# A change to a kernel

A Trainium2 kernel in raw Bass. Each change is traced through the code before it is run; then its result is given, and at the end why.

## The inputs

From the reference program:

~~~python
kernel_name = 'mk_adaln_d1_jaxref_r8_88c12a'
_drawn_inputs = setup_inputs
def setup_inputs(seed: int=0):
    np.random.seed(seed)
    _w = jnp.asarray
    def _L0_attn_setup():
        import math
        import jax, jax.numpy as jnp
        import numpy as np
        B, T, D = (2, 256, 256)
        NH, NKV = (32, 8)
        HD = D // NH
        key = jax.random.key(seed)
        kx, kq, kk, kv, ko = jax.random.split(key, 5)
        s = 1.0 / math.sqrt(D)
        return {'x': jax.random.normal(kx, (B, T, D), dtype=jnp.float32), 'wq': jax.random.normal(kq, (D, NH * HD), dtype=jnp.float32) * s, 'wk': jax.random.normal(kk, (D, NKV * HD), dtype=jnp.float32) * s, 'wv': jax.random.normal(kv, (D, NKV * HD), dtype=jnp.float32) * s, 'wo': jax.random.normal(ko, (NH * HD, D), dtype=jnp.float32) * s}
    _L0_attn_in = _L0_attn_setup()
    def _L0_ffn_setup():
        import jax, jax.numpy as jnp
        import numpy as np
        TOP_K = 4
        key = jax.random.key(seed)
        ks = jax.random.split(key, 8)
        B, S, D, E, H, HS = (2, 256, 256, 16, 128, 512)
        scaled = lambda k, shape, fan: jax.random.normal(k, shape, jnp.float32) * fan ** (-0.5)
        return {'x': jax.random.normal(ks[0], (B, S, D), jnp.float32), 'w_router': scaled(ks[1], (D, E), D), 'we1': scaled(ks[2], (E, D, H), D), 'we3': scaled(ks[3], (E, D, H), D), 'we2': scaled(ks[4], (E, H, D), H), 'ws1': scaled(ks[5], (D, HS), D), 'ws3': scaled(ks[6], (D, HS), D), 'ws2': scaled(ks[7], (HS, D), HS)}
    _L0_ffn_in = _L0_ffn_setup()
    _L0_c = _w((lambda *s: np.random.randn(*s).astype(np.float32) * 0.05)(2, 256))
    _L0_wmod = _w((lambda *s: np.random.randn(*s).astype(np.float32) * 0.05)(256, 6 * 256) * 256 ** (-0.5))
    _d = {'L0_attn_x': _L0_attn_in['x'], 'L0_attn_wq': _L0_attn_in['wq'], 'L0_attn_wk': _L0_attn_in['wk'], 'L0_attn_wv': _L0_attn_in['wv'], 'L0_attn_wo': _L0_attn_in['wo'], 'L0_ffn_w_router': _L0_ffn_in['w_router'], 'L0_ffn_we1': _L0_ffn_in['we1'], 'L0_ffn_we3': _L0_ffn_in['we3'], 'L0_ffn_we2': _L0_ffn_in['we2'], 'L0_ffn_ws1': _L0_ffn_in['ws1'], 'L0_ffn_ws3': _L0_ffn_in['ws3'], 'L0_ffn_ws2': _L0_ffn_in['ws2'], 'L0_c': _L0_c, 'L0_wmod': _L0_wmod}
    _x0 = _d['L0_attn_x']
    _d['L0_attn_x'] = jax.random.normal(jax.random.fold_in(jax.random.key(seed), 1), (2, 1024, 256), dtype=_x0.dtype)
    del _x0
    return _d
def setup_inputs(seed=0):
    import zlib
    import numpy as np
    out = dict(_drawn_inputs(seed))
    spreads = {}
    factors = {}
    for name, (base, spread) in spreads.items():
        noise = np.random.default_rng([zlib.crc32(name.encode()), seed]).standard_normal(out[name].shape)
        drawn = base * np.exp(spread * noise) if base else spread * noise
        out[name] = jnp.asarray(drawn.astype(out[name].dtype))
    for name, factor in factors.items():
        out[name] = (out[name] * factor).astype(out[name].dtype)
    return out
~~~

## The kernel

This version passes the check below. Parts that the changes do not touch are left out, as marked.

~~~python
import math
from contextlib import ExitStack
import concourse.bass as bass
from concourse import mybir
F32 = mybir.dt.float32
F32R = mybir.dt.float32r
U32 = mybir.dt.uint32
ALU = mybir.AluOpType
ACT = mybir.ActivationFunctionType
AX = mybir.AxisListType
P = 128
B, T, D = 2, 1024, 256
NH, NKV, HD = 32, 8, 8
REP = NH // NKV
DC = D // P
TT = 512
TJ = TT // P
NT = B * T // P
NPASS = B * T // TT
GROUPS = B * NKV
TC = T // P
E, H, HS, TOPK = 16, 128, 512, 4
NS = HS // H
TILES = T * TOPK // P + E - 1
NTILE = B * TILES
ROUTES = TC * TOPK
WCOLS = DC * 2 * H + D
W13 = DC * 2 * H
# ... lines 29 to 31 left out
PROD = 4 * HD
# ... lines 33 to 59 left out
SLOT_ORDER = [(s, k) for s in range(NSTEP) for k in range(3 if (s, 2) in DIFF_AT else 2)]
# ... lines 61 to 65 left out
NBUF = 3
LAG = 2
VB = 2 * (HD + 1)
# ... lines 69 to 76 left out
def block_kernel(nc, x_in, wq_in, wk_in, wv_in, wo_in, wr_in, we1_in, we3_in, we2_in,
# ... lines 78 to 84 left out
    with whole:
        def sb(stack, name, shape, dt):
            return stack.enter_context(nc.sbuf_tensor(name, shape, dt))
        def sem(name):
            return whole.enter_context(nc.semaphore(name))
        psum = whole.enter_context(nc.psum_tensor("psum", [P, 8, 512], F32))
        bank = [psum[:, i, :] for i in range(8)]
# ... lines 92 to 97 left out
        w_hi = sb(whole, "w_hi", [P, NS, WCOLS], F32R)
        w_lo = sb(whole, "w_lo", [P, NS, WCOLS], F32R)
# ... lines 100 to 139 left out
        def square_roots(act, b, ready, done):
            tiles = slice(b * TC, (b + 1) * TC)
            act.wait_ge(ready, b + 1)
            act.activation(sd[:, tiles], sd[:, tiles], ACT.Sqrt).then_inc(done, 1)
# ... lines 144 to 151 left out
        class Routing:
# ... lines 153 to 168 left out
            def logits(self, dve, link, psum_logits):
                link(dve.tensor_reduce(out=self.lmax, in_=psum_logits, axis=AX.X, op=ALU.max))
                dve.tensor_tensor(out=self.lg, in0=psum_logits, in1=self.lmax.unsqueeze(2).to_broadcast([P, TC, E]),
                                  op=ALU.subtract).then_inc(lg_ready, 1)
# ... lines 173 to 222 left out
            def places(self, dve, link):
# ... lines 224 to 227 left out
                dve.tensor_copy(posi[:, self.b], self.at).then_inc(pos_ready, 1)
# ... lines 229 to 244 left out
        KX, KU, KD, KY = 0, T, T + TT, 2 * T
        KM, KROW = KY + TT, KY + T
        qs, km = [None] * NBUF, [None] * NBUF
# ... lines 248 to 254 left out
        before = sb(attn, "before", [P, P], F32)
# ... lines 256 to 277 left out
        l_sb = y_sb[:, 1, 0:T // 4]
        y_t = [h_t[:], v_aug[:, 0:2 * DC * TT].rearrange("p (a c t) -> p a c t", a=2, c=DC)]
# ... lines 280 to 285 left out
        route_0 = wmod_sb[:].rearrange("p c n -> p (c n)")[:, 2 * WCOLS:4 * WCOLS]
        route = [Routing(b, route_0) for b in range(B)]
        w_raw = wmod_sb[:].rearrange("p c n -> p (c n)")[:, 0:2 * WCOLS].rearrange("p (k n) -> p k n", k=2)
# ... lines 289 to 318 left out
        DIAG = [s for s, (half, blocks, _) in enumerate(STEPS) if blocks[0] >= half * (TC // 2)]
# ... lines 320 to 324 left out
        var2, sqrt2, xn2_done = sem("var2_ready"), sem("sqrt2_done"), sem("xn2_done")
        resid, xt2_full, xt2_read = sem("residual_done"), sem("xt2_full"), sem("xt2_read")
        h2_dve, h2_act, hi_dve, hi_act, h2_lo_s, h2_lo1_s = [sem(n) for n in (
            "h2_by_dve", "h2_by_act", "h2_high_by_dve", "h2_high_by_act", "h2_low_done", "h2_low1_done")]
# ... lines 329 to 335 stand in the diff
            for m in range(DC):
                src = y_dram[b * NKV + 4 * m:b * NKV + 4 * m + 4].rearrange("g (h r) t -> g h r t", r=32)
                eng.dma_start(y_t[b][:, n % 2, m, :], src[:, :, at:at + HD, :]).then_inc(y_in[n], 16)
# ... lines 339 to 348 left out
        def recips_in(eng, n):
            toks = slice(n % 2 * TT, (n % 2 + 1) * TT)
            for m in range(DC):
                src = r_dram[0, 16 * m:16 * m + 16, toks].unsqueeze(1).to_broadcast([16, HD, TT])
                eng.dma_start(r_t[:, n, m, :], src).then_inc(y_in[n], 16)
        def load_expert(eng, raw, w1, w3, w2, loaded):
            cols = raw[:, 0:W13].rearrange("p (c w h) -> p c w h", c=DC, w=2)
            eng.dma_start(cols[:, :, 0, :], w1.rearrange("(c p) h -> p c h", p=P)).then_inc(loaded, 16)
            eng.dma_start(cols[:, :, 1, :], w3.rearrange("(c p) h -> p c h", p=P)).then_inc(loaded, 16)
            eng.dma_start(raw[:, W13:WCOLS], w2).then_inc(loaded, 16)
        def load_stacks(eng, group, hp):
            buf, at = group % NBUF, 64 * hp
            for a in range(2):
                rows = slice(at + a * 2 * HD, at + (a + 1) * 2 * HD)
                eng.dma_start(qs[buf][rows].bitcast(F32), q_dram[hp, group]).then_inc(stack_in[buf], 16)
            if group >= NBUF:
                eng.dma_start(qs[buf][at + PROD:at + STACK].bitcast(F32).rearrange("p h (n k) -> p (h n) k", k=P),
                              before[at + PROD:at + STACK, :].unsqueeze(1).to_broadcast([2, REP // 2 * TC, P])).then_inc(stack_in[buf], 16)
            load_keys(eng, group, hp, km, slice(KX, KD), stack_in[buf])
        def load_keys(eng, group, hp, tile, cols, loaded):
            buf = group % NBUF
            for a in range(2):
                at = 64 * hp + a * 2 * HD
                k_rows = k_dram[group * HD:(group + 1) * HD, a:a + 1, cols].to_broadcast([HD, 2, cols.stop - cols.start])
                to = slice(0, T) if tile is ks else cols
                eng.dma_start(tile[buf][at:at + 2 * HD, to].bitcast(F32), k_rows).then_inc(loaded, 16)
        def q_parts_out(eng, n, m):
            b, half = (n - 1) // 2, (n - 1) % 2
            toks, gs = slice(half * TT, (half + 1) * TT), slice(b * NKV, (b + 1) * NKV)
# ... lines 378 to 380 left out
        def turned_x(pe, n):
# ... lines 382 to 387 left out
            for c in range(DC):
                if n == 2:
                    pe.wait_ge(xt2_read, c + 1)
                for j in range(TJ):
                    last = pe.transpose(bank[T_BANKS[n - 1][c]][:, j * P:(j + 1) * P],
                                        xn2[(n - 1) // 2][:, half, j, c * P:(c + 1) * P], ident[:])
                last.then_inc(xt2_full, 1)
        def router(pe, n):
# ... lines 396 to 403 left out
            for j in range(TJ):
                tile = (n - 1) * TJ + j
                for c in range(DC):
                    last = pe.matmul(to[:, tile % TC * E:(tile % TC + 1) * E], h2[:, half, c, j * P:(j + 1) * P], wr_sb[:, c, :],
                                     start=(c == 0), stop=(c == DC - 1))
            last.then_inc(lg_full, 1)
# ... lines 410 to 421 left out
        def spread_sums(dve, half):
            dve.wait_ge(y_in[2 + half], 32)
            for m in range(DC):
                dve.wait_ge(spread, DC * half + m + 1)
                dve.tensor_tensor(out=y_t[1][:, half, m, :], in0=y_t[1][:, half, m, :], in1=bank[LATE_BANKS[half] + m][:],
                                  op=ALU.mult).then_inc(yn_dve, 1)
        def residual(dve, link, n):
            tiles, at = slice((n - 1) * TJ, n * TJ), LATE_BANKS[n - 3]
            dve.wait_ge(att_full, n + 2)
            dve.tensor_tensor(out=x_sb[:, tiles, :], in0=x_sb[:, tiles, :],
                              in1=psum[:, at:at + 2, :].rearrange("p a (c d) -> p (a c) d", c=2),
# ... lines 433 to 435 left out
        def output(pe, n):
# ... lines 437 to 439 left out
            for j in range(TJ):
                for m in range(DC):
                    last = pe.matmul(bank[LATE_BANKS[n - 3] + j // 2][:, (j % 2) * D:(j % 2 + 1) * D],
                                     y_t[1][:, n - 3, m, j * P:(j + 1) * P], wo_gated[1][:, m, :],
                                     start=(m == 0), stop=(m == DC - 1))
            last.then_inc(att_full, 1)
        def reciprocals(pe, n, m):
# ... lines 447 to 450 left out
            for q in range(4):
                last = pe.matmul(bank[LATE_BANKS[half] + m][:, q * P:(q + 1) * P], pick[:, q, m].rearrange("p c d -> p (c d)"),
                                 l_late[:, half, :], start=True, stop=True)
            last.then_inc(spread, 1)
# ... lines 455 to 463 stand in the diff
                n = 0
# ... lines 465 to 471 stand in the diff
        def late_reciprocals(dve, half):
            dve.wait_ge(l32_in[half], 16)
            dve.reciprocal(l_late[:, half, :], l_late[:, half, :]).then_inc(r32_done, 1)
# ... lines 475 to 480 left out
        def banks_of(group, s, slot):
            first = 2 * ((len(SLOT_ORDER) * group + SLOT_ORDER.index((s, slot))) % 2)
            return slice(first, first + 2)
# ... lines 484 to 487 left out
        with nc.Block() as block:
            @block.sync
            def _(sp):
                def x_load(q):
                    sp.dma_start(x_sb[:, q * TJ:(q + 1) * TJ, :], x_view[:, q * TJ:(q + 1) * TJ, :]).then_inc(x_s[q], 16)
                def wmod_load(first, n, loaded):
                    cols = slice(first * D, (first + n) * D)
# ... lines 495 to 506 left out
                def qk_parts_out(n):
                    b, half = (n - 1) // 2, (n - 1) % 2
                    sp.wait_ge(lo_done, QKV * (n - 1) + 1)
                    for to, at, width in K_OUT[half]:
                        sp.dma_start(k_dram[b * NKV * HD:(b + 1) * NKV * HD, :, to:to + width],
                                     k_parts[:, half, :, at:at + width]).then_inc(qk_out[n - 1], 16)
                    for m in range(DC if n > 2 else 1):
                        q_parts_out(sp, n, m)
                def differences_out(b):
                    sp.wait_ge(diff_made, 5 * (b + 1))
                    sp.dma_start(k_dram[b * NKV * HD:(b + 1) * NKV * HD, :, KD:KD + TT], d_parts).then_inc(diff_out, 16)
# ... lines 518 to 522 left out
                def late_keys(group):
                    for hp in range(2):
                        load_keys(sp, group, hp, km, slice(KD, KM), ky_in[group % NBUF])
# ... lines 526 to 544 left out
                def rows_in(group):
# ... lines 546 to 552 left out
                    for hp in range(2):
                        at = 64 * hp + PROD
# ... lines 555 to 612 left out
            def _(pool):
# ... lines 614 to 648 left out
                def differences(b):
# ... lines 650 to 652 left out
                    pool.tensor_tensor(out=d_parts[:, 0, :], in0=k_parts[:, 1, 0, :], in1=k_parts[:, 0, 0, :],
                                       op=ALU.subtract).then_inc(diff_made, 1)
                    pool.tensor_tensor(out=d_parts[:, 1, :], in0=k_parts[:, 1, 1, :], in1=k_parts[:, 0, 1, :],
                                       op=ALU.subtract).then_inc(diff_made, 1)
# ... lines 657 to 662 left out
                    pool.tensor_tensor(out=d_parts[:, 1, :].bitcast(F32R), in0=d_parts[:, 1, :], in1=d_parts[:, 0, :],
                                       op=ALU.subtract).then_inc(diff_made, 1)
                for b in range(B):
                    differences(b)
                def split_rows(group):
# ... lines 668 to 672 left out
                    pool.tensor_tensor(out=neg_parts[:, 1, :].bitcast(F32R), in0=neg_max_t[:], in1=neg_parts[:, 0, :],
                                       op=ALU.subtract).then_inc(split, 1)
# ... lines 675 to 687 left out
                for group in range(GROUPS):
                    for s, (half, blocks, _) in enumerate(STEPS):
                        for k in AMONG.get(s, ()) if group == GROUPS - 1 else ():
                            scatter(pool, 0, k)
                        if s in DIAG:
                            pool.wait_ge(p_full, slots(group, s))
                            n = len(blocks)
                            at = min(col for _, _, col, _ in pieces(half, blocks))
# ... lines 696 to 698 left out
                        if s == 4 and 1 <= group <= NS:
# ... lines 700 to 703 left out
                            pool.tensor_tensor(out=w_lo[:, e, :], in0=w_raw[:, e % 2, :],
                                               in1=w_hi[:, e, :].bitcast(F32), op=ALU.subtract).then_inc(lo2, 1)
# ... lines 706 to 710 left out
                        if s == 6 and 2 <= group < 2 + 4 * B:
                            b, part = (group - 2) // 4, (group - 2) % 4
                            at = slice(12 * part, min(12 * part + 12, TILES))
                            pool.dma_start(xs[b].rearrange("(a p) d -> p a d", p=P)[:, at, :],
                                           zeros.unsqueeze(1).to_broadcast([P, at.stop - at.start, D])).then_inc(zero_out, 16)
# ... lines 716 to 722 left out
                        if s == 6 and group == NKV + 3:
# ... lines 724 to 726 left out
                            for b in range(B):
                                pool.tensor_tensor(out=wo_gated[b], in0=wo_sb[:], in1=gate[:, 0, b:b + 1, :].to_broadcast([P, DC, D]),
                                                   op=ALU.mult).then_inc(wo_done, 1)
# ... lines 730 to 873 left out
            def _(pe):
                def modulation(norm, at):
                    for k in range(2 * norm, 2 * norm + 2):
                        which = MODCOLS[k]
                        for c in range(DC):
                            for kc in range(DC):
                                last = pe.matmul(bank[at][:, (k * DC + c) * B:(k * DC + c + 1) * B],
                                                 wmod_sb[:, kc, which * D + c * P:which * D + (c + 1) * P],
                                                 c_sb[:, kc, :], start=(kc == 0), stop=(kc == DC - 1))
                    last.then_inc(modc_mm, 1)
                def transposes(n):
                    half = (n - 1) % 2
                    pe.wait_ge(xn1, n)
                    for c in range(DC):
                        for j in range(TJ):
                            last = pe.transpose(bank[xt_bank(n) + c][:, j * P:(j + 1) * P],
                                                xn[:, half, j, c * P:(c + 1) * P], ident[:])
                        last.then_inc(xt_full, 1)
                def keys_of(n):
# ... lines 893 to 897 left out
                    for kc in range(DC):
                        last = pe.matmul(bank[k_bank][0:NKV * HD, :], wk_sb[:, kc, :], h_t[:, half, kc, :],
                                         start=(kc == 0), stop=(kc == DC - 1))
                    last.then_inc(k_full, 1)
                def queries_of(n, m):
# ... lines 903 to 905 left out
                    for kc in range(DC):
                        last = pe.matmul(bank[2 + m][:], wq_sb[:, kc, m::2], h_t[:, half, kc, :],
                                         start=(kc == 0), stop=(kc == DC - 1))
                    last.then_inc(q_full, 1)
                def values_of(n):
                    half = (n - 1) % 2
                    for j in range(TJ):
                        for kc in range(DC):
                            last = pe.matmul(bank[v_bank(n)][:, j * NKV * HD:(j + 1) * NKV * HD],
                                             h_t[:, half, kc, j * P:(j + 1) * P], wv_sb[:, kc, :],
                                             start=(kc == 0), stop=(kc == DC - 1))
                    last.then_inc(v_full, 1)
                def gates(g):
                    pe.wait_ge(lo_done, QKV * 3 + g + 2)
                    for b in range(B):
                        for kc in range(DC):
                            last = pe.matmul(bank[2 + g][:, b * D:(b + 1) * D], c_rep[:, kc, b, :],
                                             wmod_sb[:, kc, GATES[g] * D:(GATES[g] + 1) * D],
                                             start=(kc == 0), stop=(kc == DC - 1))
                    last.then_inc(gate_mm, 1)
# ... lines 926 to 971 left out
                def wide(n):
# ... lines 973 to 984 left out
                    for k, (hh, i) in enumerate(segments):
                        key = i * P if w == P else chunk * P
                        if not diagonal:
                            at = KU + key if key + w <= TT else KY + key
                        elif i % 4 == 0:
                            at = KX + (i + 3) * P
                        else:
                            at = (KX, KX, KY)[i % 4 - 1] + key
                        for hp in range(2):
                            rows = slice(64 * hp, 64 * hp + 64)
                            last = pe.matmul(bank[wide_bank + hp][:, k * w:(k + 1) * w], qs[buf][rows, hh, i * P:(i + 1) * P],
                                             km[buf][rows, at:at + w], start=(k == 0), stop=(k == len(segments) - 1),
                                             skip_group_check=True)
                    last.then_inc(wide_full, 1)
# ... lines 999 to 1019 left out
                def differences(group, which, first):
# ... lines 1021 to 1024 left out
                    for k, hh in enumerate(heads):
                        for hp in range(2):
                            rows = slice(64 * hp, 64 * hp + 64)
                            last = pe.matmul(bank[first + hp][:, k * w:(k + 1) * w], qs[buf][rows, hh, i * P:(i + 1) * P],
                                             km[buf][rows, KD:KD + w], start=(k == 0), stop=(k == len(heads) - 1),
                                             skip_group_check=True)
                    last.then_inc(diff_full, 1)
                def scores(group, s, slot):
                    half, blocks, n = STEPS[s]
                    buf = group % NBUF
                    first = banks_of(group, s, slot).start
# ... lines 1036 to 1046 left out
                    for k, (hh, (c, off, col, width)) in enumerate([(hh, piece) for hh in heads for piece in pieces(half, blocks)]):
                        to = width * hh if n == 1 else col
                        for hp in range(2):
                            rows = slice(64 * hp, 64 * hp + 64)
                            last = pe.matmul(bank[first + hp][:, to:to + width], ks[buf][rows, c * P:(c + 1) * P],
# ... lines 1052 to 1054 left out
                    last.then_inc(st_full, 1)
                def product(group, s):
# ... lines 1057 to 1064 left out
                    for c, off, col, width in pieces(half, blocks):
                        at = HD + 1 + (group * TC + c) * VB - half * (HD + 1)
                        for h in range(REP):
                            last = pe.matmul(bank[sum_bank][32 * h:32 * h + 32, off:TT], v_aug[:, at:at + 32],
                                             probs[(NSTEP * group + s) % (LAG + 1)][:, h, col:col + width], start=(s == 0),
                                             stop=(s == NSTEP - 1), skip_group_check=True)
                    last.then_inc(pv_done, 1)
                def output_pair(k):
# ... lines 1073 to 1077 left out
                    for i in range(2):
                        j = (2 * k + i) % TJ
                        for m in range(DC):
                            last = pe.matmul(bank[O_BANKS[k % 2]][:, i * D:(i + 1) * D], y_t[0][:, n, m, j * P:(j + 1) * P],
                                             wo_gated[0][:, m, :], start=(m == 0), stop=(m == DC - 1))
                    last.then_inc(att_full, 1)
# ... lines 1084 to 1135 left out
                product(GROUPS - 1, NSTEP - 2)
                reciprocals(pe, 3, 0)
                product(GROUPS - 1, NSTEP - 1)
# ... lines 1139 to 1144 stand in the diff
                chain.link(dve.memset(ones_at[:], 0.0))
                for hp in range(2):
                    ins = dve.memset(ones_at[64 * hp + PROD:64 * hp + STACK, :], 1.0)
                    chain.link(ins)
                for buf in range(NBUF):
                    dve.tensor_copy(ks[buf][:], ones_at[:].to_broadcast([P, T])).then_inc(ones_s, 1)
                dve.memset(max_parts[:], LEAST).then_inc(parts_set, 1)
                dve.memset(over6[:, REP, :], 0.0).then_inc(parts_set, 1)
                def modulated(norm, at):
                    cols = bank[at][:, 8 * norm:8 * norm + 8].rearrange("p (k c b) -> p b c k", k=2, c=DC)
# ... lines 1155 to 1157 left out
                def shifted(n, c):
                    b, half = (n - 1) // 2, (n - 1) % 2
                    dve.wait_ge(xt_full, DC * (n - 1) + c + 1)
                    dve.tensor_scalar(h_t[:, half, c, :], bank[xt_bank(n) + c][:], modc[:, b, 0, c, 0:1],
                                      modc[:, b, 0, c, 1:2], ALU.mult, ALU.add).then_inc(ht_dve, 1)
                def k_low(n):
                    half = (n - 1) % 2
                    dve.wait_ge(hi_done, QKV * (n - 1) + 1)
                    dve.tensor_tensor(out=k_parts[:, half, 1, :].bitcast(F32R), in0=bank[k_bank][0:NKV * HD, :],
                                      in1=k_parts[:, half, 0, :], op=ALU.subtract).then_inc(lo_done, 1)
                def q_low(n, m):
                    half = (n - 1) % 2
                    dve.wait_ge(hi_done, QKV * (n - 1) + m + 2)
                    dve.tensor_tensor(out=q_parts[half][:, 1, m, :], in0=bank[2 + m][:],
                                      in1=q_parts[half][:, 0, m, :].bitcast(F32), op=ALU.subtract).then_inc(lo_done, 1)
# ... lines 1173 to 1247 left out
                def gates(part):
# ... lines 1249 to 1255 left out
                    else:
                        dve.scalar_tensor_tensor(out=gate[:], in0=g_rows[:], scalar=0.25, in1=g_sign[:], op0=ALU.max,
                                                 op1=ALU.mult).then_inc(gate_made, 1)
# ... lines 1259 to 1269 left out
                for n in range(NPAIR * GROUPS):
# ... lines 1271 to 1277 left out
                    elif n == OUT_AT + 4:
                        variances(dve, chain.link, 0, var2)
# ... lines 1280 to 1282 left out
                deviations(dve, chain.link, 0, sqrt2)
                for n in (1, 2):
                    normal(dve, n)
                for n in (1, 2):
                    toks = slice((n - 1) * TT, n * TT)
                    for c in range(DC):
                        k = DC * (n - 1) + c + 1
                        dve.wait_ge(xt2_full, k)
                        dve.tensor_scalar(h2[:, n - 1, c, :], bank[T_BANKS[n - 1][c]][:], modc[:, 0, 1, c, 0:1],
                                          modc[:, 0, 1, c, 1:2], ALU.mult, ALU.add).then_inc(xt2_read, 1)
# ... lines 1293 to 1295 left out
                for n in (1, 2):
                    toks = slice((n - 1) * TT, n * TT)
                    dve.wait_ge(hi_dve, DC * n)
                    dve.tensor_tensor(out=h2_lo[0][:, :, toks], in0=h2[:, n - 1], in1=h2_hi[0][:, :, toks].bitcast(F32),
                                      op=ALU.subtract).then_inc(h2_lo_s, 1)
# ... lines 1301 to 1311 left out
                late_reciprocals(dve, 0)
# ... lines 1313 to 1315 left out
        pro.close()
        attn.close()
        moe = ExitStack()
# ... lines 1319 to 1325 stand in the diff
        xt, acc = [sums[:, k * 2 * D:(k + 1) * 2 * D].rearrange("p (a d) -> p a d", a=2) for k in range(2)]
        tm, gt = [sums[:, 4 * D + k * 2 * P:4 * D + (k + 1) * 2 * P].rearrange("p (a d) -> p a d", a=2) for k in range(2)]
        rows = [flat[:, k * TOPK * D:(k + 1) * TOPK * D].rearrange("p (r d) -> p r d", r=TOPK)
                for flat in (h_t[:].rearrange("p a c t -> p (a c t)"), xn[:].rearrange("p a j d -> p (a j d)")) for k in range(2)]
        w_in = sem("experts_loaded")
        ghi_done, glo_done, down_done, shared_read, shared_done = [sem(n) for n in (
            "g_high_done", "g_low_done", "down_done", "shared_read", "shared_added")]
# ... lines 1333 to 1335 left out
        t_full, t_read, u_full, t_silu, t_mult, g_full, g_read, y_full, y_copied = [sem(n) for n in (
            "tile_turned", "tile_shifted", "tile_up", "tile_silu", "tile_mult", "tile_g_turned", "tile_g_read", "tile_down", "tile_y_copied")]
        rows_in_s, begun_s, combined, o_out = [sem(f"rows_gathered_{k}") for k in range(NG)], sem("combine_begun"), sem("combined"), sem("out_written")
        X_BANKS, U_BANKS, G_BANK, Y_BANKS = (0, 1), (2, 3), 4, (6, 7)
# ... lines 1340 to 1343 left out
        FRONT, STEPS_S = NS, NPASS * NS
# ... lines 1345 to 1347 left out
        with nc.Block() as block:
            @block.sync
            def _(sp):
                for q in range(E // 4):
                    es = slice(4 * q, 4 * q + 4)
                    for w, src in enumerate((we1_in, we3_in)):
                        for c in range(DC):
                            at = c * 2 * H + w * H
                            sp.dma_start(w_all[:, es, at:at + H], src[es, c * P:(c + 1) * P, :].rearrange("e p h -> p e h")).then_inc(w_in, 16)
                    sp.dma_start(w_all[:, es, W13:WCOLS], we2_in[es].rearrange("e h d -> h e d")).then_inc(w_in, 16)
# ... lines 1358 to 1364 left out
                def store(k):
                    b, kk = k // TILES, k % TILES
                    sp.wait_ge(y_copied, k + 1)
                    sp.dma_start(ys[b][kk * P:(kk + 1) * P, :], yt[:, k % NY, :]).then_inc(y_out_s[k % NY], 16)
                for i in range(NTILE + STORE_LAG):
                    if i < NTILE:
# ... lines 1371 to 1380 left out
            def _(pool):
                def gather(b):
# ... lines 1383 to 1385 left out
                    for j in range(TC):
# ... lines 1387 to 1389 left out
                        for r in range(TOPK):
# ... lines 1391 to 1393 left out
                            elif r == 0:
                                pool.wait_ge(up1_full, FRONT + 2 + j)
                            elif r == 2:
                                pool.wait_ge(down_done, FRONT + 1 + j)
# ... lines 1398 to 1400 left out
                def scatters(*some):
                    for k in some:
                        scatter(pool, 0, k)
                scatters(6)
# ... lines 1405 to 1432 stand in the diff
                for k in range(ROUTES):
                    if k:
                        pool.wait_ge(u_full, ROUTED_AT + 4 * k // 5)
                    scatter(pool, 1, k)
                gather(0)
                gather(1)
            @block.scalar
# ... lines 1440 to 1453 stand in the diff
                        act.wait_ge(xt2_full, DC * (n - 1) + c + 1)
                        for to, done in ((h2[:, half, c, :], h2_act), (h2_hi[1][:, c, half * TT:(half + 1) * TT], hi_act)):
                            act.activation(to, bank[T_BANKS[n - 1][c]][:], ACT.Identity, scale=modc[:, 1, 1, c, 0:1],
                                           bias=modc[:, 1, 1, c, 1:2]).then_inc(done, 1)
                def shifted_rows(k):
# ... lines 1459 to 1462 left out
                    for c in range(DC):
                        last = act.activation(xt[:, k % 2, c * P:(c + 1) * P], bank[X_BANKS[k % 2]][:, c * P:(c + 1) * P], ACT.Identity,
                                              scale=modc[:, b, 1, c, 0:1], bias=modc[:, b, 1, c, 1:2])
                    last.then_inc(t_read, 1)
                def silu(k):
# ... lines 1468 to 1470 left out
                    act.activation(tm[:, k % 2, :], bank[U_BANKS[k % 2]][:, 0:P], ACT.Silu).then_inc(t_silu, 1)
                def combine_begin(n):
# ... lines 1473 to 1475 left out
                        act.wait_ge(combined, n - 1)
                    act.activation(acc[:, n % 2, :], rows[n % NG][:, 0, :], ACT.Copy, scale=wts[:, b, j, 0:1]).then_inc(begun_s, 1)
                shared_silu(0)
# ... lines 1479 to 1490 stand in the diff
                act.wait_ge(lg_ready, 2)
                act.activation(route[1].lg, route[1].lg, ACT.Exp).then_inc(lg_exp, 1)
                act.activation(tm[:, 1, 0:1], sd[:, 0:1], ACT.Silu)
                for i in range(-AHEAD_T, NTILE):
                    if i >= 0:
                        silu(i)
                    if i + AHEAD_T < NTILE:
# ... lines 1498 to 1500 left out
                for q in range(FRONT + 1, STEPS_S):
                    shared_silu(q)
                    high(q)
# ... lines 1504 to 1506 left out
            @block.tensor
            def _(pe):
# ... lines 1509 to 1527 stand in the diff
                    pe.wait_ge(x_in_s[k % NX], 16 * (k // NX + 1))
                    if k >= 2:
                        pe.wait_ge(t_read, k - 1)
                    else:
                        pe.wait_ge(silu_done, FRONT + 1)
                        pe.wait_ge(mult_done, FRONT + 1)
                    for c in range(DC):
                        last = pe.transpose(bank[X_BANKS[k % 2]][:, c * P:(c + 1) * P], xg[:, k % NX, c * P:(c + 1) * P], ident[:])
                    last.then_inc(t_full, 1)
                regs = [pe.alloc_register(f"expert{k}") for k in range(8)]
                expert = {}
                def up_rows(k):
                    if k % 4 == 0:
                        some = regs[k % 8:k % 8 + min(4, NTILE - k)]
                        pe.wait_ge(of_tile_s, 1 if k + 4 <= TILES else 2)
                        pe.reg_load(some, of_tile[0:1, k:k + len(some)])
                        for n, reg in enumerate(some):
# ... lines 1545 to 1547 left out
                    pe.wait_ge(t_read, k + 1)
                    if k >= 2:
                        pe.wait_ge(t_mult, k - 1)
                    else:
                        pe.wait_ge(shared_read, 2)
                    for c in range(DC):
                        last = pe.matmul(bank[U_BANKS[k % 2]][:, 0:2 * H], xt[:, k % 2, c * P:(c + 1) * P],
                                         w_all[:, bass.ds(expert[k], 1), c * 2 * H:(c + 1) * 2 * H].rearrange("p a n -> p (a n)"),
                                         start=(c == 0), stop=(c == DC - 1))
                    last.then_inc(u_full, 1)
# ... lines 1558 to 1564 left out
                def down_rows(k):
                    pe.wait_ge(g_read, k + 1)
                    if k >= 2:
                        pe.wait_ge(y_copied, k - 1)
                    pe.matmul(bank[Y_BANKS[k % 2]][:, 0:D], gt[:, k % 2, :],
                              w_all[:, bass.ds(expert[k], 1), W13:WCOLS].rearrange("p a n -> p (a n)"),
# ... lines 1571 to 1588 stand in the diff
                    pe.matmul(bank[Y_BANKS[1]][:, 0:P], ident[:], ident[:], start=True, stop=True)
                for i in range(-AHEAD_T, NTILE + 2):
                    if 0 <= i < NTILE:
                        up_rows(i)
                    if i + AHEAD_T < NTILE:
                        turned_rows(i + AHEAD_T)
                    if 1 <= i <= NTILE:
                        turned_g(i - 1)
                    if i >= 2:
# ... lines 1598 to 1608 stand in the diff
                chain = Chain(dve, d4, 0)
                link = chain.link
                def late_low(n):
                    toks = slice((n - 3) * TT, (n - 2) * TT)
                    dve.wait_ge(hi_act, DC * (n - 2))
                    dve.tensor_tensor(out=h2_lo[1][:, :, toks], in0=h2[:, n - 3], in1=h2_hi[1][:, :, toks].bitcast(F32),
                                      op=ALU.subtract).then_inc(h2_lo1_s, 1)
# ... lines 1616 to 1625 stand in the diff
                        dve.wait_ge(down_done, NS * (t + 1) + (half if t == NPASS - 1 else 0))
                        tiles = slice(t * TJ + 2 * half, t * TJ + 2 * half + 2)
                        if 2 * t + half:
                            dve.wait_ge(shared_done, 2 * t + half)
                        dve.tensor_tensor(out=gated, in0=bank[DOWN_BANKS[t] + half][:].rearrange("p (j d) -> p j d", j=2),
                                          in1=gate[:, 1, b:b + 1, :].to_broadcast([P, 2, D]), op=ALU.mult).then_inc(shared_read, 1)
                        dve.wait_ge(shared_read, 2 * t + half + 1)
                        dve.tensor_tensor(out=x_sb[:, tiles, :], in0=x_sb[:, tiles, :], in1=gated, op=ALU.add).then_inc(shared_done, 1)
                def product(k):
                    dve.wait_ge(t_silu, k + 1)
                    dve.tensor_tensor(out=tm[:, k % 2, :], in0=tm[:, k % 2, :], in1=bank[U_BANKS[k % 2]][:, P:2 * P],
                                      op=ALU.mult).then_inc(t_mult, 1)
# ... lines 1638 to 1642 left out
                def products_out(k):
# ... lines 1644 to 1646 left out
                    dve.tensor_tensor(out=yt[:, k % NY, :], in0=bank[Y_BANKS[k % 2]][:, 0:D], in1=gate[:, 1, k // TILES, :],
                                      op=ALU.mult).then_inc(y_copied, 1)
                def combine_part(n, part):
# ... lines 1650 to 1653 left out
                    if part < TOPK - 1:
                        link(dve.scalar_tensor_tensor(out=a, in0=rows[n % NG][:, part + 1, :], scalar=wts[:, b, j, part + 1:part + 2], in1=a,
                                                      op0=ALU.mult, op1=ALU.add))
                    else:
                        dve.tensor_tensor(out=x_sb[:, n, :], in0=x_sb[:, n, :], in1=a, op=ALU.add).then_inc(combined, 1)
# ... lines 1659 to 1678 stand in the diff
                late_low(3)
                late_low(4)
                shared_mult(FRONT)
                low(FRONT)
# ... lines 1683 to 1685 left out
                for i in range(NTILE + 2):
                    if i < NTILE:
                        product(i)
                    if 1 <= i <= NTILE:
# ... lines 1690 to 1712 left out
                for q in range(FRONT + 1, STEPS_S):
                    shared_mult(q)
                    low(q)
                    if q in (2 * NS, 3 * NS):
                        shared_sum(q // NS - 1)
# ... lines 1718 to 1721 left out
        moe.close()
# ... lines 1723 to 1742 left out
~~~

## The check

Each version is built for the chip and then run in the instruction-level simulator with its race detector on. The run must end, and the outputs must be finite and agree with the reference within bounds. A version can fail by a data race, a semaphore race, a deadlock, NaN or inf, wrong values, a read of memory that it has not written, or a refusal by the build. The simulator fills memory that was never written with NaN and refuses most reads of bytes that still belong to an earlier tile. The race detector takes semaphore waits and drains, with what follows from them, as order. Queue order serves between TensorE's matmuls and transposes, except in the row-tile case below; on another engine it does not order a compute instruction's write after an earlier compute instruction's read, whatever the distance. It also counts as data races, when nothing orders them, two engines on one PSUM bank and 32-partition quadrant, reads included; two matmuls from different row tiles of one tiling mode into one bank and quadrant; and two Pool instructions in which different Q7 cores both read or both write the same 16 partitions, the cores being counted from each operand's start partition. A wait on an engine's compute instruction covers its earlier compute instructions. Most reads of SBUF or PSUM bytes last written under another tensor's name are refused, padding included.

## Change 1, to the kernel above

~~~diff
--- before.py
+++ after.py
@@ -329,7 +329,13 @@
         lg_full = sem("logits_full")
         lg_banks = 6, 5
         O_BANKS, LATE_BANKS, T_BANKS = (4, 5), (4, 6), ((4, 5), (4, 5), (4, 5), (6, 7))
-        UP_BANKS, DOWN_BANKS = (0, 1), (2, 2, 4, 6)
+        DOWN_BANKS = (2, 2, 4, 6)
+        def up_bank(q):
+            if q == 1 or q > 2 * NS + 1 and q % 2:
+                return 2
+            return 6 if q > NS and q % 2 else 0
+        def used_before(q):
+            return max([p for p in range(q) if up_bank(p) == up_bank(q)], default=-1)
         up1_full, up3_full, silu_done, mult_done = sem("up1_full"), sem("up3_full"), sem("silu_done"), sem("mult_done")
         def sums_in(eng, n):
             b, at = n // 2, n % 2 * (HD + 1)
@@ -455,9 +461,9 @@
         def up(pe, q):
             b, at, e = q // (2 * NS), q // NS % 2 * TT, q % NS
             for m, (freed, full) in enumerate(((silu_done, up1_full), (mult_done, up3_full))):
-                if q:
-                    pe.wait_ge(freed, q)
-                elif m == 0:
+                if used_before(q) >= 0:
+                    pe.wait_ge(freed, used_before(q) + 1)
+                if q == 0 and m == 0:
                     pe.wait_ge(hi_dve, 2 * DC)
                     pe.wait_ge(h2_lo_s, 2)
                     pe.wait_ge(lo2, NS)
@@ -465,7 +471,7 @@
                 for w, h in ((w_hi, h2_hi[b]), (w_lo, h2_hi[b]), (w_hi, h2_lo[b])):
                     for c in range(DC):
                         col = c * 2 * H + m * H
-                        last = pe.matmul(bank[UP_BANKS[m]][:], w[:, e, col:col + H], h[:, c, at:at + TT],
+                        last = pe.matmul(bank[up_bank(q) + m][:], w[:, e, col:col + H], h[:, c, at:at + TT],
                                          start=(n == 0), stop=(n == 5))
                         n += 1
                 last.then_inc(full, 1)
@@ -1139,6 +1145,7 @@
                 reciprocals(pe, 3, 1)
                 output(pe, 3)
                 up(pe, 0)
+                up(pe, 1)
             @block.vector
             def _(dve):
                 chain = Chain(dve, d1, 0)
@@ -1319,7 +1326,9 @@
         w_all = sb(moe, "w_all", [P, E, WCOLS], F32)
         mid = w_raw.rearrange("p k n -> p (k n)")[:, 0:2 * TT].rearrange("p (a t) -> p a t", a=2)
         gated = w_raw.rearrange("p k n -> p (k n)")[:, 2 * TT:3 * TT].rearrange("p (j d) -> p j d", j=2)
-        g_hi, g_lo = [km[k][:, DC * T:DC * T + TT] for k in (0, 2)]
+        g_more = sb(moe, "g_more", [P, 2, TT], F32R)
+        g_hi = [km[0][:, DC * T:DC * T + TT], g_more[:, 0, :]]
+        g_lo = [km[2][:, DC * T:DC * T + TT], g_more[:, 1, :]]
         NX, NY, NG = 4, 4, 4
         late, sums = sb(moe, "late", [P, 2 * NX * D], F32), v_aug
         xg, yt = [late[:, k * NX * D:(k + 1) * NX * D].rearrange("p (a d) -> p a d", a=NX) for k in range(2)]
@@ -1405,28 +1414,28 @@
                 for m in range(DC):
                     pool.wait_ge(spread, DC + m + 1)
                     scatters(7 + 2 * m, 8 + 2 * m)
-                pool.wait_ge(up1_full, 2)
-                scatters(11, 12)
-                pool.wait_ge(up3_full, 2)
-                scatters(13)
+                pool.wait_ge(up1_full, 3)
+                scatters(11)
+                pool.wait_ge(up3_full, 3)
+                scatters(12, 13)
                 pool.wait_ge(att_full, 6)
-                scatters(14, 15, 16)
+                scatters(14, 15)
                 pool.wait_ge(down_done, 1)
-                scatters(17)
-                pool.wait_ge(up1_full, 3)
+                scatters(16, 17)
+                pool.wait_ge(down_done, 2)
                 scatters(18)
-                pool.wait_ge(up3_full, 3)
+                pool.wait_ge(up1_full, 4)
                 scatters(19)
-                pool.wait_ge(down_done, 2)
+                pool.wait_ge(up3_full, 4)
                 scatters(20, 21)
-                pool.wait_ge(up1_full, 4)
-                scatters(22)
-                pool.wait_ge(up3_full, 4)
-                scatters(23, 24)
+                pool.wait_ge(down_done, 3)
+                scatters(22, 23)
                 for c in range(2 * DC):
                     pool.wait_ge(xt2_full, 2 * DC + c + 1)
-                    scatters(25 + c)
-                pool.wait_ge(down_done, 3)
+                    scatters(24 + c)
+                pool.wait_ge(up1_full, 5)
+                scatters(28)
+                pool.wait_ge(up3_full, 5)
                 scatters(29)
                 pool.wait_ge(down_done, 4)
                 scatters(30, 31)
@@ -1440,14 +1449,14 @@
             def _(act):
                 def high(q):
                     act.wait_ge(mult_done, q + 1)
-                    if q:
-                        act.wait_ge(down_done, q)
-                    act.activation(g_hi, mid[:, q % 2, :], ACT.Copy).then_inc(ghi_done, 1)
+                    if q >= 2:
+                        act.wait_ge(down_done, q - 1)
+                    act.activation(g_hi[q % 2], mid[:, q % 2, :], ACT.Copy).then_inc(ghi_done, 1)
                 def shared_silu(q):
                     act.wait_ge(up1_full, q + 1)
                     if q >= 2:
                         act.wait_ge(glo_done, q - 1)
-                    act.activation(mid[:, q % 2, :], bank[UP_BANKS[0]][:], ACT.Silu).then_inc(silu_done, 1)
+                    act.activation(mid[:, q % 2, :], bank[up_bank(q)][:], ACT.Silu).then_inc(silu_done, 1)
                 def h2_of(n):
                     half = (n - 1) % 2
                     for c in range(DC):
@@ -1479,12 +1488,12 @@
                 high(0)
                 shared_silu(1)
                 high(1)
-                square_roots(act, 1, var2, sqrt2)
                 shared_silu(2)
                 high(2)
+                square_roots(act, 1, var2, sqrt2)
                 shared_silu(3)
+                high(3)
                 h2_of(3)
-                high(3)
                 h2_of(4)
                 shared_silu(FRONT)
                 high(FRONT)
@@ -1509,19 +1518,21 @@
                 def down(q):
                     t, e = q // NS, q % NS
                     pe.wait_ge(glo_done, q + 1)
-                    if q == NS:
+                    if q == 0:
+                        pe.wait_ge(mult_done, 2)
+                    elif q == NS:
                         pe.wait_ge(t_mult, NTILE)
                     elif q == 2 * NS:
                         pe.wait_ge(g_read, NTILE)
                         pe.wait_ge(pos_ready, 2)
                     elif q == 3 * NS:
-                        pe.wait_ge(y_copied, NTILE)
+                        pe.wait_ge(mult_done, 2 * NS + 2)
                     for js in (range(TJ),) if q < STEPS_S - 1 else (range(TJ // 2), range(TJ // 2, TJ)):
-                        for g, w in ((g_hi, w_hi), (g_lo, w_hi), (g_hi, w_lo)):
+                        for n, (g, w) in enumerate(((g_hi, w_hi), (g_lo, w_hi), (g_hi, w_lo))):
                             for j in js:
-                                first = e == 0 and g is g_hi and w is w_hi and j % 2 == 0
+                                first = e == 0 and n == 0 and j % 2 == 0
                                 last = pe.matmul(bank[DOWN_BANKS[t] + j // 2][:, (j % 2) * D:(j % 2 + 1) * D],
-                                                 g[:, j * P:(j + 1) * P], w[:, e, W13:WCOLS], start=first,
+                                                 g[q % 2][:, j * P:(j + 1) * P], w[:, e, W13:WCOLS], start=first,
                                                  stop=(e == NS - 1 and w is w_lo), skip_group_check=True)
                         last.then_inc(down_done, 1)
                 def turned_rows(k):
@@ -1571,18 +1582,17 @@
                               start=True, stop=True).then_inc(y_full, 1)
                 for m in range(DC):
                     reciprocals(pe, 4, m)
-                up(pe, 1)
+                up(pe, 2)
                 output(pe, 4)
                 down(0)
-                up(pe, 2)
                 down(1)
                 up(pe, 3)
+                down(2)
                 turned_x(pe, 3)
                 turned_x(pe, 4)
-                down(2)
+                up(pe, FRONT)
                 down(3)
                 router(pe, 3)
-                up(pe, FRONT)
                 router(pe, 4)
                 pe.wait_ge(hi_act, 2 * DC)
                 for _ in range(16):
@@ -1598,11 +1608,17 @@
                         down_rows(i - 2)
                     if i == RANK_AT:
                         route[1].ranks(pe, bank[lg_banks[1]][:, 2 * P:4 * P])
-                for q in range(FRONT + 1, STEPS_S):
-                    if q == FRONT + 1:
-                        pe.wait_ge(t_read, NTILE)
+                pe.wait_ge(t_read, NTILE)
+                pe.wait_ge(y_copied, NTILE)
+                up(pe, FRONT + 1)
+                down(FRONT)
+                up(pe, FRONT + 2)
+                for q in range(FRONT + 3, STEPS_S):
+                    if q == 2 * NS + 3:
+                        pe.wait_ge(shared_read, 4)
                     up(pe, q)
-                    down(q - 1)
+                    down(q - 2)
+                down(STEPS_S - 2)
                 down(STEPS_S - 1)
             @block.vector
             def _(dve):
@@ -1616,10 +1632,10 @@
                 def shared_mult(q):
                     dve.wait_ge(silu_done, q + 1)
                     dve.wait_ge(up3_full, q + 1)
-                    dve.tensor_tensor(out=mid[:, q % 2, :], in0=mid[:, q % 2, :], in1=bank[UP_BANKS[1]][:], op=ALU.mult).then_inc(mult_done, 1)
+                    dve.tensor_tensor(out=mid[:, q % 2, :], in0=mid[:, q % 2, :], in1=bank[up_bank(q) + 1][:], op=ALU.mult).then_inc(mult_done, 1)
                 def low(q):
                     dve.wait_ge(ghi_done, q + 1)
-                    dve.tensor_tensor(out=g_lo, in0=mid[:, q % 2, :], in1=g_hi.bitcast(F32), op=ALU.subtract).then_inc(glo_done, 1)
+                    dve.tensor_tensor(out=g_lo[q % 2], in0=mid[:, q % 2, :], in1=g_hi[q % 2].bitcast(F32), op=ALU.subtract).then_inc(glo_done, 1)
                 def shared_sum(t):
                     b = t // 2
                     for half in range(2):
@@ -1659,20 +1675,20 @@
                 def combine(n):
                     for part in range(TOPK):
                         combine_part(n, part)
+                late_reciprocals(dve, 1)
                 shared_mult(0)
-                late_reciprocals(dve, 1)
                 low(0)
+                shared_mult(1)
                 spread_sums(dve, 1)
-                shared_mult(1)
+                low(1)
+                shared_mult(2)
                 residual(dve, link, 4)
                 variances(dve, link, 1, var2)
-                low(1)
-                shared_mult(2)
+                low(2)
                 deviations(dve, link, 1, sqrt2)
                 normal(dve, 3)
+                shared_mult(3)
                 normal(dve, 4)
-                low(2)
-                shared_mult(3)
                 low(3)
                 route[0].experts(dve, link)
                 shared_sum(0)
~~~

### Trace

1. Hunks in diff order, with NS=4, STEPS_S=16, FRONT=4.
 - `UP_BANKS` becomes `up_bank(q)` and `used_before(q)`.
 - `up` waits on `used_before(q) + 1` and writes `bank[up_bank(q) + m]`.
 - The first block's PE stream gains `up(pe, 1)`.
 - `g_more` [P, 2, TT] F32R is new; `g_hi` and `g_lo` become pairs.
 - Pool scatters are re-paced.
 - ACT: `high` waits for `down_done` one step later; the silu bank, `square_roots` and `high(3)` move.
 - PE: `down` has new bank waits, and the order of up and down changes before and after the routed loop.
 - DVE: new bank and buffer indices, and a new front order.

2. Bank table for `up_bank`: q=0:0, 1:2, 2:0, 3:0, 4:0, 5:6, 6:0, 7:6, 8:0, 9:6, 10:0, 11:2, 12:0, 13:2, 14:0, 15:2. Each step takes that bank and the next. `used_before`: 0,1→-1; 2→0; 3→2; 4→3; 5→-1; 6→4; 7→5; 8→6; 9→7; 10→8; 11→1; 12→10; 13→11; 14→12; 15→13. `DOWN_BANKS` are 2-3, 2-3, 4-5, 6-7.

3. Is `up(pe, 1)` in the first block free to write banks 2-3? It has no freed wait. Score banks alternate 0-1 and 2-3. The preceding `product(GROUPS - 1, NSTEP - 1)` consumes the probabilities of the last step, whose slots cover both pairs. Its waits are left out; `up(pe, 0)` needs the same fact for 0-1. Its operands: `lo2` at NS covers all four experts, and at=0 uses the h2 part that `up(0)` already waited for. No printed line leaves a reader on 2-3.

4. Front on PE: recips(4), up 2, output 4, down 0, down 1, up 3, down 2, turned_x 3 and 4, up 4, down 3, routers.
 - up 2 needs silu and mult ≥ 1; up 3 needs ≥ 3; up 4 needs ≥ 4: each is the last user of banks 0-1.
 - down 0 writes banks 2-3, held by up 1. `pe.wait_ge(mult_done, 2)` covers bank 3, and mult 1 waited for `silu_done` 2, which covers bank 2.

5. Can the front deadlock?
 - DVE: late_reciprocals 1, mult 0, low 0, mult 1, spread_sums 1, low 1, mult 2, residual 4, variances, low 2, deviations, normal 3, mult 3, normal 4, low 3.
 - ACT: silu 0, high 0, silu 1, high 1, silu 2, high 2, roots, silu 3, high 3, h2_of 3, h2_of 4, silu 4, high 4.
 - mult 1 needs up 1, from the first block. spread_sums needs recips, which come first on PE. mult 2 needs up 2, which needs only mult 1st; it stands before output 4.
 - residual 4 needs output 4, which needs spread_sums: done. low 2 needs high 2, which needs `down_done` 1: down 0 wants glo 1 and mult 2, both earlier.
 - deviations needs roots, after high 2, which needs only mult 2 and down 0. mult 3 needs up 3, whose predecessor down 1 needs low 1: earlier.
 - turned_x 4 needs normal 4, after mult 3; up 3 is ahead of it on PE. high 3 needs `down_done` 2. low 3 then allows down 3. The chain ends.

6. Buffers `g_hi[q % 2]`. High 2 rewrites slot 0 after `down_done` 1, so down 0 has read both parts; low 0 read g_hi[0] before down 0, through `glo_done` 1. Low 2 follows high 2 through `ghi_done` 3, hence also down 0. High 15 waits for 14, down 13. The count is one increment per down until down 15, which gives two, so high's threshold q-1 always means down(q-2).
 `mid[q % 2]`: silu q waits `glo_done` q-1, thus low(q-2), and low waited for high. Unaliased at every trip.

7. `g_more` first reads: high 1 writes `g_more[:, 0, :]` whole before low 1 and down 1; low 1 writes `g_more[:, 1, :]` whole before down 1. Both writes go to F32R as before, and `bitcast(F32)` serves the subtract. Growth is 2*512*4 = 4096 bytes per partition; the total cannot be formed from the printed allocations.

8. Does dropping `g is g_hi` change the accumulation? `first = e == 0 and n == 0 and j % 2 == 0` starts each bank once. The odd j finds its bits cleared and overwrites; the Trainium skill's PSUM page states that a start clears the whole bank's bits for the quadrants, and a flagless matmul overwrites where the bit is clear. Later terms add. Correct also for t=1 reusing 2-3 and for the split last step.

9. Into the routed loop: `turned_rows` k<2 waits silu and mult ≥ 5, which frees 0-1 after up 4. `up_rows` k<2 waits `shared_read` 2, so `shared_sum(0)` has read 2-3; that sum waits `down_done` 4. Both conditions still mean what they meant.

10. After the routed loop: `t_read` NTILE frees X banks 0-1, `y_copied` NTILE frees 6-7 for up 5. Then down 4 waits `t_mult` NTILE, freeing 2-3, since product waits `t_silu`. Up 6 wants silu and mult ≥ 5.
 Loop trips: q=7 is up 7 (≥6), down 5; q=9 up 9 (≥8), down 7; q=10 up 10 (≥9), down 8 into 4-5 after `g_read` and `pos_ready`.
 q=11: `shared_read` 4 first. `shared_sum(1)` on DVE follows low 8 and waits `down_done` 8, supplied by down 7 at q=9; so the sum finishes, and banks 2-3 are free for up 11. No cycle.
 q=14: down 12 into 6-7 waits `mult_done` 10, which is mult 9, the last user of 6-7, and mult 9 follows silu 9. `shared_sum(2)` after low 12 needs `down_done` 12: down 11 at q=13, where up 13 needs only ≥ 12. Last: up 15, down 13, down 14, down 15; total 17 increments for the final sum's 16 and 17.

11. Could the lag of down stall the gathers or hidden combines? Gather needs `up1_full` 6+j and `down_done` 5+j. Once low q is done, PE can issue up(q+1) and up(q+2), whose freed counts are at most q+1, and then down q. At q=8 the sum needs only down 7. So a consumer stopped after step q still gets `down_done` q+1, the same reach as the old order. The combine placement is left out.

12. Are the h2 inputs for b=1 ready at up 8, now waiting `mult_done` 7? `late_low(3)` and `late_low(4)` precede `shared_mult(FRONT)` on DVE, and a wait covers earlier instructions; `hi_act` was waited before the routed loop. Closed.

13. Pool: scatters 7-10, 11, 12-13, 14-15, 16-17, 18, 19, 20-21, 22-23, 24-27, 28, 29, 30-31 cover every index from 7 to 31 once. Thresholds follow PE order: up 2, output 4, down 0, 1, up 3, down 2, xt2, up 4, down 3. All are reached without needing Pool in the printed lines.

14. Forecast: no printed line yields a fault. The riskiest new access is up 1's early write of banks 2-3 and their handover to down 0, closed by the last product and `mult_done` 2; up 11's is closed by `shared_read` 4. Residual risk lies in omitted first-block bank readers and in the 4 KiB of space. A pass is expected.

Verdict before the run: it passes the check (chance of passing: 81 in 100).

### Result

The version passed the check. It also gave the right result on a Trainium2 chip.

## Why change 1 passed

A near version deadlocked:

~~~text
DeadlockException: Deadlock detected!
simulate(): machine quiescent with 5 timeline(s) still parked — deadlock:
  Core 0: DVE waits for PE, PE waits for DVE.
  Core 0: DVE is stuck at I-13536 (EventSemaphore, just before kernel.py:1646): down_done (Sem223) is 7 and must be >= 8. PE I-12326 (Matmult, kernel.py:1534) would add 1, but comes 24 instructions after I-12300, where PE is stuck; 9 more instructions would add to it.
[cut]
~~~

From that version to this one:

~~~diff
--- before.py
+++ after.py
@@ -332,5 +332,5 @@
         DOWN_BANKS = (2, 2, 4, 6)
         def up_bank(q):
-            if q == 1 or q > 2 * NS and q % 2:
+            if q == 1 or q > 2 * NS + 1 and q % 2:
                 return 2
             return 6 if q > NS and q % 2 else 0
@@ -1527,5 +1527,5 @@
                         pe.wait_ge(pos_ready, 2)
                     elif q == 3 * NS:
-                        pe.wait_ge(mult_done, 2 * NS)
+                        pe.wait_ge(mult_done, 2 * NS + 2)
                     for js in (range(TJ),) if q < STEPS_S - 1 else (range(TJ // 2), range(TJ // 2, TJ)):
                         for n, (g, w) in enumerate(((g_hi, w_hi), (g_lo, w_hi), (g_hi, w_lo))):
@@ -1615,5 +1615,5 @@
                 up(pe, FRONT + 2)
                 for q in range(FRONT + 3, STEPS_S):
-                    if q == 2 * NS + 1:
+                    if q == 2 * NS + 3:
                         pe.wait_ge(shared_read, 4)
                     up(pe, q)
~~~

The place that could most easily break is the reuse of banks 2-3 after `down` steps 4 to 7. PE must wait until `shared_sum(1)` has read them, and that sum needs `down_done` 8, which `down(7)` supplies.

In the near version `up_bank` gave step 9 bank 2, so `pe.wait_ge(shared_read, 4)` stood at q = 9, ahead of `up(pe, 9)` and `down(7)`. DVE, after `low(8)`, waits in `shared_sum(1)`. The message has `down_done` at 7 and needing 8. The increment on I-12326 comes 24 instructions after the place where PE is stuck: 12 matmuls of `up(9)` plus 12 of `down(7)`. PE is therefore likely at the `shared_read` wait; the message does not print its semaphore.

Here `q > 2 * NS + 1 and q % 2` leaves step 9 on banks 6-7, and the wait moves to q = 11. `down(7)` is then issued at q = 9, before the wait, so the sum can finish. Step 9 now being the last user of 6-7, `down(12)` waits for `mult_done` 10, not 8.

The rule comes from the code: in-order streams may not put a wait ahead of the increment that its supplier needs. The message confirms it.

The trace in hindsight. Step 10 decided it: at q = 11 it found `down_done` 8 "supplied by down 7 at q=9", ahead of the `shared_read` wait, and it tied `down(12)` to `mult_done` 10. Recounted, both hold: `down(q - 2)` at q = 9 is `down(7)`, and `up_bank(9)` is 6. 

Step 3 rested on left-out waits of `product` for the free state of banks 2-3, and step 11 left the combine placement and parts of `gather` unseen. The pass settles the space doubt of step 7, and the detector reported no conflict from the early `up(pe, 1)`. The chip gave the right result as well.

To carry over. When a pipeline is made one step deeper and a PSUM bank is reused, check that the wait for the bank's reader stands after the producer steps which that reader itself waits for. Recompute the last user of every bank when the bank table shifts.
